# Ordering the reuse of the per-group edge-scalar tile in the Vector engine's edge loop of a raw-Bass GNN + MoE kernel

A Trainium2 kernel in raw Bass, reviewed for correctness before it was run.

## The reference

~~~python
import numpy as np
import jax
import jax.numpy as jnp
def _softmax(x, axis=-1):
    return jax.nn.softmax(x, axis=axis)
def _gelu(x):
    return jax.nn.gelu(x, approximate=True)
def _silu(x):
    return jax.nn.silu(x)
def _sigmoid(x):
    return jax.nn.sigmoid(x)
def _layernorm(x, axis=-1, eps=1e-05):
    m = jnp.mean(x, axis=axis, keepdims=True)
    v = jnp.var(x, axis=axis, keepdims=True)
    return (x - m) / jnp.sqrt(v + eps)
def _scatter_add(tgt, idx, src, axis=0):
    return tgt.at[idx].add(src)
def _segment_sum(src, seg, n):
    return jax.ops.segment_sum(src, seg, n)
kernel_name = 'mk_gnn_ffn_d1_gnn_r8_458abf'
def setup_inputs(seed: int=0):
    np.random.seed(seed)
    _w = jnp.asarray
    def _rec_inputs():
        import jax
        import jax.numpy as jnp
        _gk = jax.random.key(seed)
        x = -7.329e-05 + 0.9999 * jax.random.normal(jax.random.fold_in(_gk, 1), (1250, 512), jnp.float32)
        _s = jax.random.randint(jax.random.fold_in(_gk, 2), (20000,), 0, 1250, jnp.int32)
        _d = jax.random.randint(jax.random.fold_in(_gk, 3), (20000,), 0, 1250, jnp.int32)
        _loop = jnp.arange(1250, dtype=jnp.int32)
        src = jnp.concatenate([_s, _d, _loop])
        dst = jnp.concatenate([_d, _s, _loop])
        _o = jnp.argsort(dst, stable=True)
        src = src[_o]
        dst = dst[_o]
        edge_weight = jax.random.uniform(jax.random.fold_in(_gk, 12), (41250,), jnp.float32, 0.0, 0.999998)
        return (x, src, dst, edge_weight)
    x, src, dst, edge_weight = _rec_inputs()
    def _L0_gnn_setup():
        import jax, jax.numpy as jnp
        import numpy as np
        N = 12500
        E = 100000
        IN_FEATS = 512
        N_HIDDEN = 128
        key = jax.random.key(seed)
        k1, k2, k3, k4, k5, k6 = jax.random.split(key, 6)
        inputs = jax.random.normal(k1, (N, IN_FEATS), dtype=jnp.float32)
        edge_index = jax.random.randint(k2, (2, E), 0, N, dtype=jnp.int64)
        edge_attr = jax.random.uniform(k3, (E,), dtype=jnp.float32)
        s_gcn = jnp.sqrt(6.0 / (IN_FEATS + N_HIDDEN)).astype(jnp.float32)
        W_gcn = jax.random.uniform(k4, (IN_FEATS, N_HIDDEN), dtype=jnp.float32, minval=-s_gcn, maxval=s_gcn)
        b_gcn = jnp.zeros((N_HIDDEN,), dtype=jnp.float32)
        s_fc = jnp.sqrt(6.0 / (N_HIDDEN + IN_FEATS)).astype(jnp.float32)
        W_fc = jax.random.uniform(k5, (IN_FEATS, N_HIDDEN), dtype=jnp.float32, minval=-s_fc, maxval=s_fc)
        b_fc = jax.random.uniform(k6, (IN_FEATS,), dtype=jnp.float32, minval=-1.0 / np.sqrt(N_HIDDEN), maxval=1.0 / np.sqrt(N_HIDDEN))
        return {'inputs': inputs, 'edge_index': edge_index, 'edge_attr': edge_attr, 'W_gcn': W_gcn, 'b_gcn': b_gcn, 'W_fc': W_fc, 'b_fc': b_fc}
    _L0_gnn_all = _L0_gnn_setup()
    _L0_gnn_in = {k: v for k, v in _L0_gnn_all.items() if k in ('W_gcn', 'b_gcn', 'W_fc', 'b_fc')}
    del _L0_gnn_all
    def _L0_ffn_setup():
        import jax, jax.numpy as jnp
        import numpy as np
        B, T, D, F, E, TOP_K = (8, 512, 512, 256, 8, 2)
        def _moe_forward(x, Wr, W1, W2):
            b, t, d = x.shape
            e = Wr.shape[1]
            xf = x.reshape(-1, d)
            n = xf.shape[0]
            logits = xf @ Wr
            probs = jax.nn.softmax(logits, axis=-1)
            w, idx = jax.lax.top_k(probs, TOP_K)
            w = w.astype(xf.dtype)
            gates = jnp.zeros((n, e), xf.dtype).at[jnp.arange(n)[:, None], idx].add(w)
            def body(acc, expert):
                w1, w2, g = expert
                h = jax.nn.gelu(xf @ w1, approximate=False)
                return (acc + g[:, None] * (h @ w2), None)
            out, _ = jax.lax.scan(body, jnp.zeros_like(xf), (W1, W2, gates.T))
            return out.reshape(b, t, d)
        key = jax.random.key(seed)
        k1, k2, k3, k4 = jax.random.split(key, 4)
        x = jax.random.normal(k1, (B, T, D), jnp.float32)
        Wr = jax.random.normal(k2, (D, E), jnp.float32) * (1.0 / np.sqrt(D))
        W1 = jax.random.normal(k3, (E, D, F), jnp.float32) * (1.0 / np.sqrt(D))
        W2 = jax.random.normal(k4, (E, F, D), jnp.float32) * (1.0 / np.sqrt(F))
        return {'x': x, 'Wr': Wr, 'W1': W1, 'W2': W2}
    _L0_ffn_all = _L0_ffn_setup()
    _L0_ffn_in = {k: v for k, v in _L0_ffn_all.items() if k in ('Wr', 'W1', 'W2')}
    del _L0_ffn_all
    return {'x': x, 'src': src, 'dst': dst, 'edge_weight': edge_weight, 'L0_gnn_W_gcn': _L0_gnn_in['W_gcn'], 'L0_gnn_b_gcn': _L0_gnn_in['b_gcn'], 'L0_gnn_W_fc': _L0_gnn_in['W_fc'], 'L0_gnn_b_fc': _L0_gnn_in['b_fc'], 'L0_ffn_Wr': _L0_ffn_in['Wr'], 'L0_ffn_W1': _L0_ffn_in['W1'], 'L0_ffn_W2': _L0_ffn_in['W2']}
def reference(x, src, dst, edge_weight, L0_gnn_W_gcn, L0_gnn_b_gcn, L0_gnn_W_fc, L0_gnn_b_fc, L0_ffn_Wr, L0_ffn_W1, L0_ffn_W2):
    import jax
    import jax.numpy as jnp
    def _L0_gnn_ref(inputs, edge_index, edge_attr, W_gcn, b_gcn, W_fc, b_fc):
        import jax, jax.numpy as jnp
        import numpy as np
        N = 12500
        E = 100000
        IN_FEATS = 512
        N_HIDDEN = 128
        x = inputs @ W_gcn
        src, dst = (edge_index[0], edge_index[1])
        msg = x[src] * edge_attr[:, None]
        h = jax.ops.segment_sum(msg, dst, num_segments=inputs.shape[0]) + b_gcn
        return h @ W_fc.T + b_fc
    def _L0_ffn_ref(x, Wr, W1, W2):
        import jax, jax.numpy as jnp
        import numpy as np
        B, T, D, F, E, TOP_K = (8, 512, 512, 256, 8, 2)
        def _moe_forward(x, Wr, W1, W2):
            b, t, d = x.shape
            e = Wr.shape[1]
            xf = x.reshape(-1, d)
            n = xf.shape[0]
            logits = xf @ Wr
            probs = jax.nn.softmax(logits, axis=-1)
            w, idx = jax.lax.top_k(probs, TOP_K)
            w = w.astype(xf.dtype)
            gates = jnp.zeros((n, e), xf.dtype).at[jnp.arange(n)[:, None], idx].add(w)
            def body(acc, expert):
                w1, w2, g = expert
                h = jax.nn.gelu(xf @ w1, approximate=False)
                return (acc + g[:, None] * (h @ w2), None)
            out, _ = jax.lax.scan(body, jnp.zeros_like(xf), (W1, W2, gates.T))
            return out.reshape(b, t, d)
        return _moe_forward(x, Wr, W1, W2)
    edge_index = jnp.stack([src, dst])
    x = x + _L0_gnn_ref(_layernorm(x, axis=-1), edge_index, edge_weight, L0_gnn_W_gcn, L0_gnn_b_gcn, L0_gnn_W_fc, L0_gnn_b_fc)
    x = x + _L0_ffn_ref(_layernorm(x, axis=-1)[None], L0_ffn_Wr, L0_ffn_W1, L0_ffn_W2)[0]
    return x
_drawn_inputs = setup_inputs
def setup_inputs(seed=0):
    import zlib
    import numpy as np
    out = dict(_drawn_inputs(seed))
    spreads = {'L0_gnn_b_gcn': (0.0, 0.297)}
    factors = {'L0_gnn_b_fc': 2.87}
    for name, (base, spread) in spreads.items():
        noise = np.random.default_rng([zlib.crc32(name.encode()), seed]).standard_normal(out[name].shape)
        drawn = base * np.exp(spread * noise) if base else spread * noise
        out[name] = jnp.asarray(drawn.astype(out[name].dtype))
    for name, factor in factors.items():
        out[name] = (out[name] * factor).astype(out[name].dtype)
    return out
~~~

## The kernel before

This version failed with a data race:

~~~text
RaceCondition: Single-core race (core 0)
WRITE(group_sc) without proper synchronization with prior op READ(group_sc) which is DVE instruction #137, but this WRITE is only synchronized with DVE instructions through #136.
Prior Instruction I-1212 : DVE TensorScalarPtr wait:S[adjacency_product]>=1 out=[dt.bfloat16@one_src_set:[[1024, 128], [1, 128]]] in=[dt.bfloat16@iota_b_set:[[128, 128], [1, 128]], dt.float32@group_sc_set+24:[[80, 128], [1, 1]]] op0=AluOpType.is_equal reverse0=False op1=AluOpType.bypass reverse1=False apply_transpose=False is_tensor_scalar_addr=False is_scalar_tensor_tensor=False is_tensor_tensor_scan=False negate_second_output=False 
Current Instruction I-1252 : DVE TensorCopy out=[dt.float32@group_sc_set:[[80, 128], [1, 80]]] in=[dt.float32@edge_sc_set+16:[[1680, 128], [336, 5], [1, 16]]]  update:S[vector_step]++1
~~~

~~~python
from contextlib import ExitStack
import numpy as np
import concourse.bass as bass
from concourse import mybir
ALU = mybir.AluOpType
ACT = mybir.ActivationFunctionType
AX = mybir.AxisListType
F32 = mybir.dt.float32
F16 = mybir.dt.float16
BF16 = mybir.dt.bfloat16
I32 = mybir.dt.int32
P = 128
NODES, DIM, HID = 1250, 512, 128
EDGES = 41250
EXPERTS, FFN = 8, 256
EPS = 1e-5
KD = DIM // P
KF = FFN // P
TILES = -(-NODES // P)
LAST_ROWS = NODES - (TILES - 1) * P
PAD_NODES = TILES * P
GROUP = 16
GROUPS = 7
CHUNKS = 3
CT = GROUP * GROUPS
SPAN = P // GROUP
KEYS = TILES * SPAN
assert CT * CHUNKS * P >= EDGES and CT <= P
FULL_TILES = EDGES // P
REST = EDGES - FULL_TILES * P
LAST_FULL = FULL_TILES - 2 * CT
STEP = GROUP * P * NODES // EDGES
SLACK = 28
CHUNK_STEP = STEP * GROUPS
WINDOW = (GROUPS - 1) * STEP + P
assert WINDOW <= 512
HCOLS = (CHUNKS - 1) * CHUNK_STEP + WINDOW
NODE_TILES = [(0, 3), (3, 3), (6, 4)]
for _c, (_a, _n) in enumerate(NODE_TILES[:-1]):
    assert (_a + _n) * P <= (_c + 1) * CHUNK_STEP - SLACK
MAXT = max(n for _, n in NODE_TILES)
WS = 256.0
QUAD = 4
RING = 8
C_ID = 0
C_IOTA = C_ID + P
C_REP = C_IOTA + P
C_MASK = C_REP + P
C_START = C_MASK + GROUPS
C_DL = C_START + CHUNKS
C_LT = C_DL + 1
C_SEL = C_LT + EXPERTS * EXPERTS
NCONST = C_SEL + EXPERTS * P
def constants():
    c = np.zeros((P, NCONST), np.float32)
    p = np.arange(P)
    c[:, C_ID:C_ID + P] = np.eye(P)
    c[:, C_IOTA:C_IOTA + P] = p[None, :]
    c[:CT, C_REP:C_REP + P] = (p[:CT, None] % GROUP) == (p[None, :] // SPAN)
    c[:CT, C_MASK:C_MASK + GROUPS] = (p[:CT, None] // GROUP) == np.arange(GROUPS)[None, :]
    c[:CT, C_START:C_START + CHUNKS] = (p[:CT, None] // GROUP) * STEP + np.arange(CHUNKS)[None, :] * CHUNK_STEP - SLACK
    c[:, C_DL] = p % SPAN
    i = np.arange(EXPERTS)
    c[:, C_LT:C_LT + 64] = (i[None, :] < i[:, None]).astype(np.float32).reshape(1, 64)
    sel = (p[:3 * EXPERTS, None] % EXPERTS) == i[None, :]
    c[:3 * EXPERTS, C_SEL:] = np.repeat(sel, P, axis=1)
    return c
def gnn_moe_kernel(nc, x, src, dst, ew, w_gcn, b_gcn, w_fc, b_fc, w_r, w1, w2, const, out):
    ctx = ExitStack()
    with ctx:
        def sb(name, shape, dt=F32):
            return ctx.enter_context(nc.sbuf_tensor(name, shape, dt))
        def sem(name):
            return ctx.enter_context(nc.semaphore(name))
        cst = sb("cst", [P, NCONST])
        xs = sb("xs", [P, TILES, DIM])
        src_i = sb("src_i", [CT, CHUNKS, P], I32)
        dst_i = sb("dst_i", [CT, CHUNKS, P], I32)
        w_row = sb("w_row", [CT, CHUNKS, P])
        lo_i = sb("lo_i", [CT, CHUNKS, P], I32)
        hi_i = sb("hi_i", [CT, CHUNKS, P], I32)
        dl = sb("dl", [CT, CHUNKS, P])
        rel = sb("rel", [CT, CHUNKS, P])
        clip = sb("clip", [CT, CHUNKS, P])
        ok_span = sb("ok_span", [CT, CHUNKS, P])
        ok_win = sb("ok_win", [CT, CHUNKS, P])
        ROW_KEY, ROW_LO, ROW_W = range(3)
        rows = sb("rows", [CT, 3, CHUNKS, P])
        w_slow = sb("w_slow", [CT, CHUNKS, P])
        start_rel = sb("start_rel", [CT, CHUNKS])
        start_sel = sb("start_sel", [CT, CHUNKS, GROUPS])
        bad = sb("bad", [P, 1])
        bad_row = sb("bad_row", [1, 2])
        flag = sb("flag", [1, 1], I32)
        NSC = 5
        edge_sc = sb("edge_sc", [P, NSC, CHUNKS * CT])
        w_hi16 = sb("w_hi16", [P, 2, CT], BF16)
        group_sc = sb("group_sc", [P, NSC, GROUP])
        dval = sb("dval", [P, CHUNKS * GROUPS])
        iota_b = sb("iota_b", [P, P], BF16)
        one_src = sb("one_src", [P, RING, P], BF16)
        one_key = sb("one_key", [P, RING, 3, KEYS], BF16)
        adj = sb("adj", [P, TILES, GROUP * SPAN])
        part_h = sb("part_h", [P, HID])
        one_dst = sb("one_dst", [P, P])
        hT = sb("hT", [P, HCOLS])
        wg = sb("wg", [P, KD, HID])
        wfc = sb("wfc", [P, KD, HID])
        wfcT = sb("wfcT", [P, DIM])
        bg = sb("bg", [P, 1])
        bfc = sb("bfc", [1, DIM])
        wr = sb("wr", [P, KD, EXPERTS])
        wr_h = sb("wr_h", [P, 2, KD, EXPERTS], F16)
        xg = sb("xg", [P, TILES, HID])
        stats = sb("stats", [P, 6])
        mv = sb("mv", [P, MAXT, 2])
        std = sb("std", [P, MAXT])
        rstd = sb("rstd", [P, MAXT])
        nmr = sb("nmr", [P, MAXT])
        xn = sb("xn", [P, 2, DIM])
        xT = sb("xT", [P, KD, P])
        xT_h = sb("xT_h", [P, 2, KD, MAXT * P], F16)
        stage = sb("stage", [P, 2, KD * FFN])
        w1_h = sb("w1_h", [P, EXPERTS, 2, KD, FFN], F16)
        w2_h = sb("w2_h", [P, EXPERTS, 2, KF, DIM], F16)
        sel_b = sb("sel_b", [3 * EXPERTS, EXPERTS * P], BF16)
        lg = sb("lg", [P, MAXT, EXPERTS])
        mx = sb("mx", [P, MAXT])
        pr = sb("pr", [P, MAXT, EXPERTS])
        sm = sb("sm", [P, MAXT])
        cmp_gt = sb("cmp_gt", [P, MAXT, EXPERTS, EXPERTS])
        cmp_eq = sb("cmp_eq", [P, MAXT, EXPERTS, EXPERTS])
        rank = sb("rank", [P, MAXT, EXPERTS])
        g_b = sb("g_b", [P, 3, MAXT, EXPERTS], BF16)
        g_f = sb("g_f", [P, MAXT, 3, EXPERTS])
        gT = sb("gT", [3 * EXPERTS, MAXT * P], BF16)
        moe_f = sb("moe_f", [P, 2, KF, MAXT * P])
        act_o = moe_f[:, 0, :, :]
        hg = moe_f[:, 1, :, :]
        hg_h = sb("hg_h", [P, 2, KF, MAXT * P], F16)
        res = sb("res", [P, 2, DIM])
        ident = cst[:, C_ID:C_ID + P]
        iota = cst[:, C_IOTA:C_IOTA + P]
        bank = [ctx.enter_context(nc.psum_tensor(f"bank{i}", [P, 512], F32)) for i in range(8)]
        Y = bank[0:4]
        HPRE = bank[4:6]
        ADJ = bank[0:2]
        MIX = bank[6]
        HT = bank[7]
        s_const, s_edges, s_x, s_w, s_out = sem("const_in"), sem("edges_in"), sem("x_in"), sem("w_in"), sem("out_done")
        s_pad = sem("pads_cleared")
        s_stage = [sem("stage_in0"), sem("stage_in1")]
        s_split = sem("expert_weights_split")
        s_scaled = sem("expert_weights_scaled")
        s_whi = sem("expert_weights_high")
        dv = sem("vector_step")
        ac = sem("scalar_step")
        s_rows = sem("edge_rows_ready")
        s_edgeT = sem("edge_rows_transposed")
        s_edgesc = sem("edge_scalars_ready")
        s_badT = sem("bad_transposed")
        s_flag = sem("flag_ready")
        s_dval = sem("window_rows_ready")
        s_mv = sem("norm_stats_ready")
        s_std = sem("norm_std_ready")
        s_rstd = sem("norm_scale_ready")
        s_xn = sem("normalised_ready")
        s_xnT = sem("normalised_transposed")
        s_xT = sem("transposed_copied")
        s_xg_ps = sem("xg_product")
        s_xg = sem("xg_ready")
        s_wfcT_ps = sem("wfc_transposed")
        s_wfcT = sem("wfc_ready")
        s_bfc_ps = sem("bfc_broadcast")
        s_xb = sem("x_plus_bias")
        s_one = sem("one_hots_ready")
        s_adj_ps = sem("adjacency_product")
        s_adj = sem("adjacency_copied")
        s_agg_ps = sem("aggregate_product")
        s_agg = sem("aggregate_copied")
        s_odst = sem("window_one_hot_ready")
        s_comb = sem("window_product")
        s_hT = sem("aggregate_added")
        s_fc = sem("fc_product")
        s_x2 = sem("x_plus_graph_layer")
        s_xh = sem("transposed_high")
        s_xl = sem("transposed_low")
        s_lg = sem("logits_product")
        s_sub = sem("logits_less_max")
        s_exp = sem("exp_ready")
        s_gf = sem("gates_ready")
        s_gT_ps = sem("gates_transposed")
        s_gT = sem("gates_rows_ready")
        s_gb = sem("gates_broadcast")
        s_h = sem("hidden_product")
        s_gelu = sem("gelu_ready")
        s_hg = sem("gated_ready")
        s_hh = sem("gated_high")
        s_hl = sem("gated_low")
        s_y = sem("expert_sum")
        s_res = sem("result_ready")
        s_prep = sem("constants_cast")
        s_slowT = sem("slow_transposed")
        s_slow_sc = sem("slow_scalars")
        s_slow_v = sem("slow_operand_ready")
        s_slow_p = sem("slow_product_ready")
        s_slow_add = sem("slow_added")
        s_slow_iota = sem("slow_iota")
        slow_sc = sb("slow_sc", [P, 3, CHUNKS * CT])
        slow_f = sb("slow_f", [CT, 2, CHUNKS, P])
        slow_gw = sb("slow_gw", [P, HID])
        slow_one = sb("slow_one", [P, PAD_NODES])
        slow_iota = adj[:, :, :].rearrange("p b n -> p (b n)")
        slow_turn = moe_f[:, :, :, :].rearrange("p a k n -> p (a k n)")[:, 0:PAD_NODES]
        block = ctx.enter_context(nc.Block())
        def edge_view(a, t0, n):
            return a[t0 * P:(t0 + n) * P].rearrange("(t e) -> t e", e=P)
        EDGE_DMAS = 3 * (CHUNKS + 1)
        W_DMAS = 5
        @block.sync
        def _(sp):
            sp.dma_start(cst[:, :], const[:, :]).then_inc(s_const, 16)
            sp.wait_ge(s_pad, 1)
            for a, t in ((src, src_i), (dst, dst_i), (ew, w_row)):
                for c in range(CHUNKS):
                    n = CT if c < CHUNKS - 1 else LAST_FULL
                    sp.dma_start(t[0:n, c, :], edge_view(a, c * CT, n)).then_inc(s_edges, 16)
                sp.dma_start(t[LAST_FULL:LAST_FULL + 1, CHUNKS - 1, 0:REST],
                             a[FULL_TILES * P:EDGES].rearrange("(t e) -> t e", t=1)).then_inc(s_edges, 16)
            sp.dma_start(wg[:, :, :], w_gcn.rearrange("(k p) h -> p k h", p=P)).then_inc(s_w, 16)
            sp.dma_start(wfc[:, :, :], w_fc.rearrange("(k p) h -> p k h", p=P)).then_inc(s_w, 16)
            sp.dma_start(bg[:, :], b_gcn.rearrange("(p a) -> p a", a=1)).then_inc(s_w, 16)
            sp.dma_start(bfc[:, :], b_fc.rearrange("(a n) -> a n", a=1)).then_inc(s_w, 16)
            sp.dma_start(wr[:, :, :], w_r.rearrange("(k p) e -> p k e", p=P)).then_inc(s_w, 16)
            for n in range(2 * EXPERTS):
                e = n // 2
                if n >= 2:
                    sp.wait_ge(s_split, n - 1)
                w = w1[e].rearrange("(k p) f -> p k f", p=P) if n % 2 == 0 else w2[e].rearrange("(k p) d -> p k d", p=P)
                sp.dma_start(stage[:, n % 2, :].rearrange("p (k f) -> p k f", k=KD if n % 2 == 0 else KF), w)\
                  .then_inc(s_stage[n % 2], 16)
        def results(eng):
            for t in range(TILES):
                eng.wait_ge(s_res, t + 1)
                r = P if t < TILES - 1 else LAST_ROWS
                eng.dma_start(out[t * P:t * P + r, :], res[0:r, t % 2, :]).then_inc(s_out, 16)
            eng.wait_ge(s_out, 16 * TILES)
        @block.gpsimd
        def _(pool):
            for t in (src_i, dst_i):
                pool.memset(t[96:CT, CHUNKS - 1, :], 0)
            pool.memset(w_row[96:CT, CHUNKS - 1, :], 0.0).then_inc(s_pad, 1)
            pool.memset(xs[96:P, TILES - 1, :], 0.0).then_inc(s_pad, 1)
            pool.wait_ge(s_pad, 2)
            for a, b in ((0, 3), (3, 6), (6, TILES - 1)):
                pool.dma_start(xs[:, a:b, :], x[a * P:b * P, :].rearrange("(t p) d -> p t d", p=P)).then_inc(s_x, 16)
            pool.dma_start(xs[0:LAST_ROWS, TILES - 1, :], x[(TILES - 1) * P:NODES, :]).then_inc(s_x, 16)
            for n in range(2 * EXPERTS):
                pool.wait_ge(s_stage[n % 2], 16 * (n // 2 + 1))
                pool.tensor_scalar(stage[:, n % 2, :], stage[:, n % 2, :], WS, None, ALU.mult).then_inc(s_scaled, 1)
                pool.wait_ge(s_scaled, n + 1)
                pool.wait_ge(s_whi, n + 1)
                dest = (w1_h if n % 2 == 0 else w2_h)[:, n // 2, :, :, :].rearrange("p s k f -> p s (k f)")
                pool.tensor_tensor(dest[:, 1, :], stage[:, n % 2, :], dest[:, 0, :], ALU.subtract).then_inc(s_split, 1)
            results(pool)
        @block.scalar
        def _(act):
            def split_high(n):
                act.wait_ge(s_scaled, n + 1)
                dest = (w1_h if n % 2 == 0 else w2_h)[:, n // 2, :, :, :].rearrange("p s k f -> p s (k f)")
                act.activation(dest[:, 0, :], stage[:, n % 2, :], ACT.Copy).then_inc(s_whi, 1)
            for t in range(TILES):
                act.wait_ge(s_mv, t + 1)
                act.activation(std[:, t % MAXT:t % MAXT + 1], mv[:, t % MAXT, 1:2], ACT.Sqrt).then_inc(s_std, 1)
                act.wait_ge(s_rstd, t + 1)
                if t >= 2:
                    act.wait_ge(s_xnT, t - 1)
                act.activation(xn[:, t % 2, :], xs[:, t, :], ACT.Identity, bias=nmr[:, t % MAXT:t % MAXT + 1],
                               scale=rstd[:, t % MAXT:t % MAXT + 1]).then_inc(s_xn, 1)
                act.wait_ge(s_xnT, t + 1)
                if t >= 1:
                    act.wait_ge(s_xg_ps, t)
                act.activation(xT[:, :, :], bank[t % 2][:, :].rearrange("p (k n) -> p k n", k=KD), ACT.Copy)\
                   .then_inc(s_xT, 1)
                act.wait_ge(s_xg_ps, t + 1)
                act.activation(xg[:, t, :], bank[2 + t % 2][:, 0:HID], ACT.Copy).then_inc(s_xg, 1)
            for n in range(2 * EXPERTS):
                split_high(n)
            def edge_group(c, j):
                g = c * GROUPS + j
                for i in range(GROUP // QUAD):
                    act.wait_ge(s_adj_ps, g * (GROUP // QUAD) + i + 1)
                    o = adj[:, :, QUAD * i * SPAN:QUAD * (i + 1) * SPAN].rearrange("p b (t s) -> p t b s", t=QUAD)
                    act.activation(o, ADJ[i % 2][:, 0:QUAD * KEYS].rearrange("p (t b s) -> p t b s", t=QUAD, s=SPAN),
                                   ACT.Copy).then_inc(s_adj, 1)
                act.wait_ge(s_agg_ps, g + 1)
                act.activation(part_h[:, :], MIX[:, 0:HID], ACT.Copy).then_inc(s_agg, 1)
            def prepare(c):
                a, n = NODE_TILES[c]
                for t in range(a, a + n):
                    act.wait_ge(s_mv, TILES + t + 1)
                    act.activation(std[:, t - a:t - a + 1], mv[:, t - a, 1:2], ACT.Sqrt).then_inc(s_std, 1)
                    act.wait_ge(s_rstd, TILES + t + 1)
                    act.wait_ge(s_xnT, TILES + t - 1)
                    act.activation(xn[:, t % 2, :], xs[:, t, :], ACT.Identity, bias=nmr[:, t - a:t - a + 1],
                                   scale=rstd[:, t - a:t - a + 1]).then_inc(s_xn, 1)
                    act.wait_ge(s_xnT, TILES + t + 1)
                    act.activation(xT_h[:, 0, :, (t - a) * P:(t - a + 1) * P],
                                   HPRE[t % 2][:, :].rearrange("p (k n) -> p k n", k=KD), ACT.Copy).then_inc(s_xh, 1)
                act.wait_ge(s_sub, c + 1)
                act.activation(pr[:, 0:n, :], lg[:, 0:n, :], ACT.Exp).then_inc(s_exp, 1)
            def expert(c, e):
                a, n = NODE_TILES[c]
                w = n * P
                for f in range(KF):
                    k = (c * EXPERTS + e) * KF + f
                    act.wait_ge(s_h, k + 1)
                    if k >= KF:
                        act.wait_ge(s_hg, k - KF + 1)
                    act.activation(act_o[:, f, 0:w], HPRE[f][:, 0:w], ACT.Gelu, scale=1.0 / WS).then_inc(s_gelu, 1)
                    act.wait_ge(s_hg, k + 1)
                    if k >= KF:
                        act.wait_ge(s_y, c * EXPERTS + e)
                    act.activation(hg_h[:, 0, f, 0:w], hg[:, f, 0:w], ACT.Copy).then_inc(s_hh, 1)
            for c in range(CHUNKS):
                for j in range(GROUPS):
                    edge_group(c, j)
                prepare(c)
                for e in range(EXPERTS):
                    expert(c, e)
        @block.vector
        def _(dve):
            steps = [0]
            def step(ins):
                steps[0] += 1
                ins.then_inc(dv, 1)
                dve.wait_ge(dv, steps[0])
            dve.wait_ge(s_edges, 16 * EDGE_DMAS)
            dve.wait_ge(s_const, 16)
            dve.wait_ge(s_pad, 1)
            dve.tensor_scalar(lo_i[:, :, :], src_i[:, :, :], P - 1, None, ALU.bitwise_and)
            dve.tensor_scalar(hi_i[:, :, :], src_i[:, :, :], 7, None, ALU.logical_shift_right)
            dve.tensor_tensor(dl[:, :, :], dst_i[:, :, :], dst_i[:, :, 0:1].broadcast_to([CT, CHUNKS, P]), ALU.subtract)
            starts = cst[0:CT, C_START:C_START + CHUNKS]
            dve.tensor_tensor(rel[:, :, :], dst_i[:, :, :],
                              starts.rearrange("p (c o) -> p c o", o=1).broadcast_to([CT, CHUNKS, P]), ALU.subtract)
            step(dve.tensor_tensor(start_rel[:, :], dst_i[:, :, 0], starts, ALU.subtract))
            dve.tensor_copy(rows[:, ROW_LO, :, :], lo_i[:, :, :])
            dve.scalar_tensor_tensor(out=rows[:, ROW_KEY, :, :], in0=hi_i[:, :, :], scalar=float(SPAN),
                                     in1=dl[:, :, :], op0=ALU.mult, op1=ALU.add)
            step(dve.tensor_scalar(clip[:, :, :], dl[:, :, :], 0.0, float(SPAN - 1), ALU.max, ALU.min))
            step(dve.tensor_tensor(ok_span[:, :, :], clip[:, :, :], dl[:, :, :], ALU.is_equal))
            step(dve.tensor_scalar(clip[:, :, :], rel[:, :, :], 0.0, float(P - 1), ALU.max, ALU.min))
            step(dve.tensor_tensor(ok_win[:, :, :], clip[:, :, :], rel[:, :, :], ALU.is_equal))
            step(dve.tensor_tensor(ok_span[:, :, :], ok_span[:, :, :], ok_win[:, :, :], ALU.mult))
            step(dve.tensor_tensor(rows[:, ROW_W, :, :], w_row[:, :, :], ok_span[:, :, :], ALU.mult))
            dve.tensor_tensor(start_sel[:, :, :],
                              start_rel[:, :].rearrange("p (c o) -> p c o", o=1).broadcast_to([CT, CHUNKS, GROUPS]),
                              cst[0:CT, C_MASK:C_MASK + GROUPS].rearrange("p (o j) -> p o j", o=1)
                              .broadcast_to([CT, CHUNKS, GROUPS]), ALU.mult)
            dve.memset(bad[:, :], 0.0)
            step(dve.tensor_tensor(w_slow[:, :, :], w_row[:, :, :], rows[:, ROW_W, :, :], ALU.subtract))
            dve.tensor_reduce(bad[0:CT, :], w_slow[:, :, :], AX.XY, ALU.max, apply_absolute_value=True)\
               .then_inc(s_rows, 1)
            dve.tensor_copy(iota_b[:, :], iota)
            dve.tensor_copy(sel_b[:, :], cst[0:3 * EXPERTS, C_SEL:C_SEL + EXPERTS * P])
            dve.wait_ge(s_w, 16 * W_DMAS)
            step(dve.tensor_scalar(wr_h[:, 0, :, :], wr[:, :, :], WS, None, ALU.mult))
            dve.scalar_tensor_tensor(out=wr_h[:, 1, :, :], in0=wr[:, :, :], scalar=WS, in1=wr_h[:, 0, :, :],
                                     op0=ALU.mult, op1=ALU.subtract)
            step(dve.memset(hT[:, :], 0.0))
            dve.tensor_scalar(hT[:, :], hT[:, :], bg[:, 0:1], None, ALU.add).then_inc(s_prep, 1)
            dve.wait_ge(s_badT, 1)
            step(dve.tensor_reduce(bad_row[:, 0:1], bank[6][0:1, 0:P], AX.X, ALU.max))
            step(dve.tensor_scalar(bad_row[:, 1:2], bad_row[:, 0:1], 0.0, None, ALU.is_gt))
            dve.tensor_copy(flag[:, :], bad_row[:, 1:2]).then_inc(s_flag, 1)
            dve.wait_ge(s_edgeT, CHUNKS + 1)
            dve.tensor_scalar(dval[:, :], bank[7][:, 0:CHUNKS * GROUPS], cst[:, C_DL:C_DL + 1], None, ALU.add)\
               .then_inc(s_dval, 1)
            for c in range(CHUNKS):
                col = slice(c * CT, (c + 1) * CT)
                step(dve.tensor_copy(edge_sc[:, 0:3, col],
                                     bank[3 + c][:, 0:3 * CT].rearrange("p (a t) -> p a t", a=3)))
                step(dve.tensor_copy(w_hi16[:, 0, :], edge_sc[:, 2, col]))
                step(dve.tensor_tensor(edge_sc[:, 3, col], edge_sc[:, 2, col], w_hi16[:, 0, :], ALU.subtract))
                step(dve.tensor_copy(w_hi16[:, 1, :], edge_sc[:, 3, col]))
                dve.tensor_tensor(edge_sc[:, 4, col], edge_sc[:, 3, col], w_hi16[:, 1, :], ALU.subtract)\
                   .then_inc(s_edgesc, 1)
            def norm_stats(t, slot, xt):
                step(dve.bn_stats(stats[:, :], xt))
                step(dve.bn_aggr(mv[:, slot, :], stats[:, :]))
                dve.tensor_scalar(mv[:, slot, 1:2], mv[:, slot, 1:2], EPS, None, ALU.add).then_inc(s_mv, 1)
                dve.wait_ge(s_std, t + 1)
                step(dve.reciprocal(rstd[:, slot:slot + 1], std[:, slot:slot + 1]))
                dve.scalar_tensor_tensor(out=nmr[:, slot:slot + 1], in0=mv[:, slot, 0:1], scalar=-1.0,
                                         in1=rstd[:, slot:slot + 1], op0=ALU.mult, op1=ALU.mult).then_inc(s_rstd, 1)
            dve.wait_ge(s_x, 64)
            for t in range(TILES):
                if t >= MAXT:
                    dve.wait_ge(s_xn, t - MAXT + 1)
                norm_stats(t, t % MAXT, xs[:, t, :])
            dve.wait_ge(s_bfc_ps, 1)
            dve.wait_ge(s_xn, TILES)
            for t in range(TILES):
                dve.tensor_tensor(xs[:, t, :], xs[:, t, :], bank[7][:, :], ALU.add).then_inc(s_xb, 1)
            dve.wait_ge(s_wfcT_ps, 1)
            dve.tensor_copy(wfcT[:, :], bank[6][:, :]).then_inc(s_wfcT, 1)
            slow = dve.value_load(flag[0:1, 0:1], min_val=0, max_val=1)
            with dve.If(slow > 0):
                dve.tensor_copy(slow_f[:, 0, :, :], src_i[:, :, :])
                dve.tensor_copy(slow_f[:, 1, :, :], dst_i[:, :, :]).then_inc(s_slow_sc, 1)
                dve.wait_ge(s_slowT, 1)
                for c in range(CHUNKS):
                    dve.tensor_copy(slow_sc[:, :, c * CT:(c + 1) * CT],
                                    bank[c][:, 0:3 * CT].rearrange("p (a t) -> p a t", a=3)).then_inc(s_slow_sc, 1)
                dve.wait_ge(s_slow_sc, 1 + CHUNKS)
                for b in range(TILES):
                    ins = dve.tensor_scalar(slow_iota[:, b * P:(b + 1) * P], iota, float(b * P), None, ALU.add)
                ins.then_inc(s_slow_iota, 1)
                dve.wait_ge(s_slow_iota, 1)
                with dve.Fori(0, FULL_TILES + 1) as t:
                    dve.tensor_scalar(slow_one[:, :], slow_iota, slow_sc[:, 0, bass.ds(t, 1)], None,
                                      ALU.is_equal).then_inc(s_slow_v, 1)
                    dve.wait_ge(s_slow_p, t * 3 + 1)
                    for b in range(3):
                        w = min(512, PAD_NODES - 512 * b)
                        dve.tensor_copy(slow_turn[:, 512 * b:512 * b + w], bank[3 + b][:, 0:w])
                    dve.tensor_scalar(slow_one[:, :], slow_iota, slow_sc[:, 1, bass.ds(t, 1)], None,
                                      ALU.is_equal).then_inc(s_slow_v, 1)
                    dve.wait_ge(s_slow_p, t * 3 + 2)
                    dve.tensor_scalar(slow_gw[:, :], bank[2][:, 0:HID], slow_sc[:, 2, bass.ds(t, 1)], None,
                                      ALU.mult).then_inc(s_slow_v, 1)
                    dve.wait_ge(s_slow_p, t * 3 + 3)
                    for b in range(3):
                        w = min(512, PAD_NODES - 512 * b)
                        ins = dve.tensor_tensor(hT[:, SLACK + 512 * b:SLACK + 512 * b + w], bank[3 + b][:, 0:w],
                                                hT[:, SLACK + 512 * b:SLACK + 512 * b + w], ALU.add)
                    ins.then_inc(s_slow_add, 1)
                    dve.wait_ge(s_slow_add, t + 1)
            dve.end_ifs()
            def edge_group(c, j):
                g = c * GROUPS + j
                if j == 0:
                    dve.wait_ge(s_edgesc, c + 1)
                step(dve.tensor_copy(group_sc[:, :, :],
                                     edge_sc[:, :, g * GROUP:(g + 1) * GROUP]))
                for i in range(GROUP):
                    t = g * GROUP + i
                    if t >= RING:
                        dve.wait_ge(s_adj_ps, (t - RING) // QUAD + 1)
                    r = i % RING
                    dve.tensor_scalar(one_src[:, r, :], iota_b[:, :], group_sc[:, 1, i:i + 1], None, ALU.is_equal)
                    for k in range(3):
                        ins = dve.tensor_scalar(one_key[:, r, k, :], iota_b[:, 0:KEYS], group_sc[:, 0, i:i + 1],
                                                group_sc[:, 2 + k, i:i + 1], ALU.is_equal, ALU.mult)
                    ins.then_inc(s_one, 1)
                if g >= 1:
                    dve.wait_ge(s_comb, g)
                dve.tensor_scalar(one_dst[:, :], iota, dval[:, g:g + 1], None, ALU.is_equal).then_inc(s_odst, 1)
            def add_chunk(c):
                dve.wait_ge(s_comb, (c + 1) * GROUPS)
                cols = slice(c * CHUNK_STEP, c * CHUNK_STEP + WINDOW)
                dve.tensor_tensor(hT[:, cols], HT[:, 0:WINDOW], hT[:, cols], ALU.add).then_inc(s_hT, 1)
                dve.wait_ge(s_hT, c + 1)
            def prepare(c):
                a, n = NODE_TILES[c]
                for t in range(a, a + n):
                    dve.wait_ge(s_fc, t + 1)
                    step(dve.tensor_tensor(xs[:, t, :], Y[t % 2][:, :], xs[:, t, :], ALU.add))
                    norm_stats(TILES + t, t - a, xs[:, t, :])
                    dve.wait_ge(s_xh, t + 1)
                    dve.tensor_tensor(xT_h[:, 1, :, (t - a) * P:(t - a + 1) * P],
                                      HPRE[t % 2][:, :].rearrange("p (k n) -> p k n", k=KD),
                                      xT_h[:, 0, :, (t - a) * P:(t - a + 1) * P], ALU.subtract).then_inc(s_xl, 1)
                dve.wait_ge(s_lg, c + 1)
                def along(t2, inner):
                    return t2.rearrange("p (n o) -> p n o", o=1).broadcast_to([P, n, inner])
                L = MIX[:, 0:n * EXPERTS].rearrange("p (n e) -> p n e", n=n)
                step(dve.tensor_reduce(mx[:, 0:n], L, AX.X, ALU.max))
                step(dve.tensor_tensor(lg[:, 0:n, :], L, along(mx[:, 0:n], EXPERTS), ALU.subtract))
                dve.tensor_scalar(lg[:, 0:n, :], lg[:, 0:n, :], 1.0 / WS, None, ALU.mult).then_inc(s_sub, 1)
                dve.wait_ge(s_exp, c + 1)
                step(dve.tensor_reduce(sm[:, 0:n], pr[:, 0:n, :], AX.X, ALU.add))
                step(dve.reciprocal(sm[:, 0:n], sm[:, 0:n]))
                step(dve.tensor_tensor(pr[:, 0:n, :], pr[:, 0:n, :], along(sm[:, 0:n], EXPERTS), ALU.mult))
                pj = pr[:, 0:n, :].rearrange("p n (o j) -> p n o j", o=1).broadcast_to([P, n, EXPERTS, EXPERTS])
                pi = pr[:, 0:n, :].rearrange("p n (i o) -> p n i o", o=1).broadcast_to([P, n, EXPERTS, EXPERTS])
                lt = cst[:, C_LT:C_LT + 64].rearrange("p (o i j) -> p o i j", o=1, i=EXPERTS)\
                    .broadcast_to([P, n, EXPERTS, EXPERTS])
                dve.tensor_tensor(cmp_gt[:, 0:n, :, :], pj, pi, ALU.is_gt)
                step(dve.tensor_tensor(cmp_eq[:, 0:n, :, :], pj, pi, ALU.is_equal))
                step(dve.tensor_tensor(cmp_eq[:, 0:n, :, :], cmp_eq[:, 0:n, :, :], lt, ALU.mult))
                step(dve.tensor_tensor(cmp_gt[:, 0:n, :, :], cmp_gt[:, 0:n, :, :], cmp_eq[:, 0:n, :, :], ALU.add))
                step(dve.tensor_reduce(rank[:, 0:n, :], cmp_gt[:, 0:n, :, :], AX.X, ALU.add))
                step(dve.tensor_scalar(rank[:, 0:n, :], rank[:, 0:n, :], 1.5, None, ALU.is_lt))
                step(dve.tensor_tensor(pr[:, 0:n, :], pr[:, 0:n, :], rank[:, 0:n, :], ALU.mult))
                for k in range(3):
                    step(dve.tensor_copy(g_b[:, k, 0:n, :], pr[:, 0:n, :]))
                    if k == 0 and c:
                        dve.wait_ge(s_gT_ps, c)
                    ins = dve.tensor_copy(g_f[:, 0:n, k, :], g_b[:, k, 0:n, :])
                    if k < 2:
                        step(dve.tensor_tensor(pr[:, 0:n, :], pr[:, 0:n, :], g_b[:, k, 0:n, :], ALU.subtract))
                ins.then_inc(s_gf, 1)
                dve.wait_ge(s_gT_ps, c + 1)
                dve.tensor_copy(gT[:, 0:n * P], HT[0:3 * EXPERTS, 0:n * P]).then_inc(s_gT, 1)
            def expert(c, e):
                a, n = NODE_TILES[c]
                w = n * P
                G = Y[3] if n < MAXT else MIX
                for f in range(KF):
                    k = (c * EXPERTS + e) * KF + f
                    dve.wait_ge(s_gelu, k + 1)
                    dve.wait_ge(s_gb, c * EXPERTS + e + 1)
                    if k >= KF:
                        dve.wait_ge(s_hh, k - KF + 1)
                        dve.wait_ge(s_hl, k - KF + 1)
                    dve.tensor_tensor(hg[:, f, 0:w], act_o[:, f, 0:w], G[:, 0:w], ALU.mult).then_inc(s_hg, 1)
                for f in range(KF):
                    k = (c * EXPERTS + e) * KF + f
                    dve.wait_ge(s_hh, k + 1)
                    dve.tensor_tensor(hg_h[:, 1, f, 0:w], hg[:, f, 0:w], hg_h[:, 0, f, 0:w],
                                      ALU.subtract).then_inc(s_hl, 1)
            def finish(c):
                a, n = NODE_TILES[c]
                dve.wait_ge(s_y, (c + 1) * EXPERTS)
                for t in range(a, a + n):
                    if t >= 2:
                        dve.wait_ge(s_out, 16 * (t - 1))
                    dve.scalar_tensor_tensor(out=res[:, t % 2, :], in0=Y[t - a][:, :], scalar=1.0 / WS,
                                             in1=xs[:, t, :], op0=ALU.mult, op1=ALU.add).then_inc(s_res, 1)
            for c in range(CHUNKS):
                for j in range(GROUPS):
                    edge_group(c, j)
                add_chunk(c)
                prepare(c)
                for e in range(EXPERTS):
                    expert(c, e)
                finish(c)
        @block.tensor
        def _(pe):
            pe.wait_ge(s_const, 16)
            pe.wait_ge(s_rows, 1)
            pe.transpose(bank[6][0:1, 0:P], bad[:, 0:1], ident).then_inc(s_badT, 1)
            for c in range(CHUNKS):
                for a in range(3):
                    ins = pe.transpose(bank[3 + c][:, a * CT:(a + 1) * CT], rows[:, a, c, :], cst[0:CT, C_ID:C_ID + CT])
                ins.then_inc(s_edgeT, 1)
            pe.matmul(bank[7][:, 0:CHUNKS * GROUPS], cst[0:CT, C_REP:C_REP + P],
                      start_sel[:, :, :].rearrange("p c j -> p (c j)"), start=True, stop=True).then_inc(s_edgeT, 1)
            pe.wait_ge(s_w, 16 * W_DMAS)
            for t in range(TILES):
                pe.wait_ge(s_xn, t + 1)
                if t >= 2:
                    pe.wait_ge(s_xT, t - 1)
                for k in range(KD):
                    ins = pe.transpose(bank[t % 2][:, k * P:(k + 1) * P], xn[:, t % 2, k * P:(k + 1) * P], ident)
                ins.then_inc(s_xnT, 1)
                pe.wait_ge(s_xT, t + 1)
                if t >= 2:
                    pe.wait_ge(s_xg, t - 1)
                if t == 1:
                    pe.wait_ge(s_edgesc, 1)
                for k in range(KD):
                    ins = pe.matmul(bank[2 + t % 2][:, 0:HID], xT[:, k, :], wg[:, k, :], start=(k == 0), stop=(k == KD - 1))
                ins.then_inc(s_xg_ps, 1)
            pe.wait_ge(s_dval, 1)
            pe.matmul(bank[7][:, :], ones_row(cst), bfc[:, :],
                      start=True, stop=True).then_inc(s_bfc_ps, 1)
            pe.wait_ge(s_flag, 1)
            for k in range(KD):
                ins = pe.transpose(bank[6][:, k * P:(k + 1) * P], wfc[:, k, :], ident)
            ins.then_inc(s_wfcT_ps, 1)
            slow = pe.value_load(flag[0:1, 0:1], min_val=0, max_val=1)
            with pe.If(slow > 0):
                pe.wait_ge(s_slow_sc, 1)
                pe.wait_ge(s_xg, TILES)
                for c in range(CHUNKS):
                    for a in range(3):
                        row = slow_f[:, a, c, :] if a < 2 else w_slow[:, c, :]
                        ins = pe.transpose(bank[c][:, a * CT:(a + 1) * CT], row, cst[0:CT, C_ID:C_ID + CT])
                ins.then_inc(s_slowT, 1)
                pe.wait_ge(s_slow_sc, 1 + CHUNKS)
                with pe.Fori(0, FULL_TILES + 1) as t:
                    pe.wait_ge(s_slow_v, t * 3 + 1)
                    pe.wait_ge(s_slow_add, t)
                    for b in range(TILES):
                        ins = pe.transpose(bank[3 + b // 4][:, (b % 4) * P:(b % 4 + 1) * P],
                                           slow_one[:, b * P:(b + 1) * P], ident)
                    ins.then_inc(s_slow_p, 1)
                    pe.wait_ge(s_slow_v, t * 3 + 2)
                    for b in range(TILES):
                        ins = pe.matmul(bank[2][:, 0:HID], slow_turn[:, b * P:(b + 1) * P], xg[:, b, :],
                                        start=(b == 0), stop=(b == TILES - 1))
                    ins.then_inc(s_slow_p, 1)
                    pe.wait_ge(s_slow_v, t * 3 + 3)
                    for b in range(3):
                        w = min(512, PAD_NODES - 512 * b)
                        ins = pe.matmul(bank[3 + b][:, 0:w], slow_gw[:, :], slow_one[:, 512 * b:512 * b + w],
                                        start=True, stop=True)
                    ins.then_inc(s_slow_p, 1)
                pe.wait_ge(s_slow_add, FULL_TILES + 1)
            pe.end_ifs()
            pe.wait_ge(s_xg, TILES)
            pe.wait_ge(s_wfcT, 1)
            pe.wait_ge(s_xb, TILES)
            pe.wait_ge(s_prep, 1)
            def edge_group(c, j):
                g = c * GROUPS + j
                for i in range(GROUP):
                    t = g * GROUP + i
                    pe.wait_ge(s_one, t + 1)
                    if i % QUAD == 0 and t >= 2 * QUAD:
                        pe.wait_ge(s_adj, t // QUAD - 1)
                    o = ADJ[i // QUAD % 2][:, i % QUAD * KEYS:(i % QUAD + 1) * KEYS]
                    for k in range(3):
                        ins = pe.matmul(o, one_src[:, i % RING, :], one_key[:, i % RING, k, :],
                                        start=(k == 0), stop=(k == 2))
                    if i % QUAD == QUAD - 1:
                        ins.then_inc(s_adj_ps, 1)
                pe.wait_ge(s_adj, (g + 1) * (GROUP // QUAD))
                if g >= 1:
                    pe.wait_ge(s_agg, g)
                for b in range(TILES):
                    ins = pe.matmul(MIX[:, 0:HID], adj[:, b, :], xg[:, b, :], start=(b == 0), stop=(b == TILES - 1))
                ins.then_inc(s_agg_ps, 1)
                pe.wait_ge(s_agg, g + 1)
                pe.wait_ge(s_odst, g + 1)
                pe.matmul(HT[:, j * STEP:j * STEP + P], part_h[:, :], one_dst[:, :], start=(j == 0),
                          stop=(j == GROUPS - 1), skip_group_check=True).then_inc(s_comb, 1)
            def prepare(c):
                a, n = NODE_TILES[c]
                pe.wait_ge(s_hT, c + 1)
                if c:
                    pe.wait_ge(s_res, a)
                for t in range(a, a + n):
                    if t >= a + 2:
                        pe.wait_ge(s_xl, t - 1)
                    pe.matmul(Y[t % 2][:, :], hT[:, SLACK + t * P:SLACK + (t + 1) * P], wfcT[:, :],
                              start=True, stop=True).then_inc(s_fc, 1)
                    pe.wait_ge(s_xn, TILES + t + 1)
                    if t >= a + 2:
                        pe.wait_ge(s_xh, t - 1)
                    for k in range(KD):
                        ins = pe.transpose(HPRE[t % 2][:, k * P:(k + 1) * P], xn[:, t % 2, k * P:(k + 1) * P], ident)
                    ins.then_inc(s_xnT, 1)
                pe.wait_ge(s_xl, a + n)
                for t in range(n):
                    terms = [(x_h, w_h, k) for x_h, w_h in ((0, 0), (0, 1), (1, 0)) for k in range(KD)]
                    for m, (x_h, w_h, k) in enumerate(terms):
                        ins = pe.matmul(MIX[:, t * EXPERTS:(t + 1) * EXPERTS], xT_h[:, x_h, k, t * P:(t + 1) * P],
                                        wr_h[:, w_h, k, :], start=(m == 0), stop=(m == len(terms) - 1))
                ins.then_inc(s_lg, 1)
                pe.wait_ge(s_gf, c + 1)
                for t in range(n):
                    ins = pe.transpose(HT[0:3 * EXPERTS, t * P:(t + 1) * P],
                                       g_f[:, t, :, :].rearrange("p k e -> p (k e)"), ident)
                ins.then_inc(s_gT_ps, 1)
                pe.wait_ge(s_gT, c + 1)
            def expert(c, e):
                a, n = NODE_TILES[c]
                w = n * P
                G = Y[3] if n < MAXT else MIX
                q = c * EXPERTS + e
                if q:
                    pe.wait_ge(s_hg, q * KF)
                pe.matmul(G[:, 0:w], sel_b[:, e * P:(e + 1) * P], gT[:, 0:w], start=True, stop=True).then_inc(s_gb, 1)
                for f in range(KF):
                    if q:
                        pe.wait_ge(s_gelu, (q - 1) * KF + f + 1)
                    terms = [(w_h, x_h, k) for w_h, x_h in ((0, 0), (0, 1), (1, 0)) for k in range(KD)]
                    for m, (w_h, x_h, k) in enumerate(terms):
                        ins = pe.matmul(HPRE[f][:, 0:w], w1_h[:, e, w_h, k, f * P:(f + 1) * P], xT_h[:, x_h, k, 0:w],
                                        start=(m == 0), stop=(m == len(terms) - 1))
                    ins.then_inc(s_h, 1)
                pe.wait_ge(s_hl, (q + 1) * KF)
                pe.wait_ge(s_hh, (q + 1) * KF)
                for t in range(n):
                    terms = [(h_h, w_h, k) for k in range(KF) for h_h, w_h in ((0, 0), (0, 1), (1, 0))]
                    for m, (h_h, w_h, k) in enumerate(terms):
                        ins = pe.matmul(Y[t][:, :], hg_h[:, h_h, k, t * P:(t + 1) * P], w2_h[:, e, w_h, k, :],
                                        start=(e == 0 and m == 0), stop=(e == EXPERTS - 1 and m == len(terms) - 1),
                                        skip_group_check=True)
                ins.then_inc(s_y, 1)
            for c in range(CHUNKS):
                if c:
                    pe.wait_ge(s_res, NODE_TILES[c][0])
                for j in range(GROUPS):
                    edge_group(c, j)
                prepare(c)
                if c == 0:
                    pe.wait_ge(s_split, 2 * EXPERTS)
                for e in range(EXPERTS):
                    expert(c, e)
def ones_row(cst):
    return cst[0:1, C_SEL:C_SEL + P]
_INS = ["x", "src", "dst", "edge_weight", "L0_gnn_W_gcn", "L0_gnn_b_gcn", "L0_gnn_W_fc", "L0_gnn_b_fc",
        "L0_ffn_Wr", "L0_ffn_W1", "L0_ffn_W2"]
def kernel(**inputs):
    import concourse.bacc as bacc
    from concourse.bass_utils import run_bass_kernel_spmd
    nc = bacc.Bacc("TRN2", target_bir_lowering=False, num_devices=1)
    arrays, args = {}, []
    for name in _INS:
        a = np.ascontiguousarray(inputs[name])
        arrays[f"in_{name}"] = a
        args.append(nc.dram_tensor(f"in_{name}", a.shape, mybir.dt.from_np(a.dtype), kind="ExternalInput").ap())
    arrays["in_constants"] = constants()
    args.append(nc.dram_tensor("in_constants", (P, NCONST), F32, kind="ExternalInput").ap())
    out = nc.dram_tensor("out", (NODES, DIM), F32, kind="ExternalOutput").ap()
    gnn_moe_kernel(nc, *args, out)
    r = run_bass_kernel_spmd(nc, [arrays], core_ids=[0])
    return r.results[0]["out"]
~~~

## The change

The Vector engine copies sixteen tiles' worth of edge scalars into `group_sc` and then builds source and key one-hots from it, reading columns of it as per-partition scalars. From the second group on, the change makes the engine wait on `s_one`, the semaphore its own one-hot instructions raise, until all sixteen tiles of the previous group are finished. Only then does it overwrite `group_sc` for the next group. The rest of the pipeline (aggregation, FC layer, layernorm, routing, experts) stays as it was.

~~~diff
--- before.py
+++ after.py
@@ -441,8 +441,10 @@
             def edge_group(c, j):
                 g = c * GROUPS + j
                 if j == 0:
                     dve.wait_ge(s_edgesc, c + 1)
+                if g:
+                    dve.wait_ge(s_one, g * GROUP)
                 step(dve.tensor_copy(group_sc[:, :, :],
                                      edge_sc[:, :, g * GROUP:(g + 1) * GROUP]))
                 for i in range(GROUP):
                     t = g * GROUP + i
~~~

## The check

The check is the build for the chip, then a run in the instruction-level simulator with its race detector on. The run must end, and the outputs must be finite and agree with the reference within bounds. The ways it can end:

A. it passes
B. a data race: two accesses to the same memory (SBUF, PSUM or DRAM) that nothing orders, a PSUM bank conflict among them
C. a semaphore race: a wait that different increments can meet, or an increment or clear that is not ordered with a wait and can change what the wait sees
D. deadlock or hang: instructions wait on each other for ever, whether the build finds the cycle, the simulator stops, or the run times out
E. NaN or inf turns up in an output or on the way
F. wrong values: finite, but they differ from the reference by more than the check allows
G. a read of memory that was never written or still holds another tile's data, or an access out of bounds
H. the build refuses the kernel: no space, an operand or instruction that the hardware rules do not allow, or a check of the builder such as low-precision accumulation
I. the chip stops the program with an error

## The review, before the run

**The reported race.** The old report names the read at `group_sc+24`, which is row 1, i=8. The last ring wait of a group, `s_adj_ps >= (t - RING) // QUAD + 1` at i=15, covers only tiles 0..7, so reads from i=8 on were unordered.

`s_one` is raised once per tile, on the k=2 `one_key` instruction. After group g-1 it stands at exactly 16g, and the new wait asks for `g * GROUP`. That covers all readers. Only DVE raises `s_one`, and the producers precede the wait in program order, so there is no cycle and no ambiguity. `step` still orders the copy before its readers.

**Edge loop, all 21 groups.**
- `one_src`/`one_key`: the slot for tile t is rewritten once the quad of t-8 is counted in `s_adj_ps`. Safe.
- `ADJ` banks: PE waits `s_adj >= t // QUAD - 1`, so quad q-2 is evacuated. Four quads per group keep bank parity. Safe.
- `adj`: ACT ends each group on `s_agg_ps >= g+1`, so PE has read it before the next group writes. Safe.
- `part_h`: `s_agg_ps` for group g follows the HT matmul of g-1 in PE order. Safe.
- `one_dst`: `s_comb >= g`. Safe.
- `HT`: STEP=62, windows overlap, WINDOW=500. Only j=0 has `start`; later windows add where bits are set and overwrite elsewhere, as the Trainium skill's "PSUM — Partial Sum Buffer" describes. All 500 columns are written before `add_chunk` reads them.
- `hT`: chunk reads are 28..412, 412..796 and 796..1308. Later adds start at 434 and 868, so finished columns stay untouched.

**Bank reuse across phases.** For c≥1, PE waits `s_res` for 3 then 6 before writing ADJ (=Y[0:2]). In `prepare`, `s_xl >= t-1` frees both Y and HPRE two tiles back. G is Y[3] while n=3 and MIX when n=4, so it never meets an accumulating Y bank. Its rewrite waits `s_hg >= q*KF`.

**Expert loop.**
- `act_o` is guarded by `s_hg`, and `hg` by `s_hh` and `s_hl`.
- `hg_h[0]` is guarded by `s_y >= q`.
- `hg_h[1]` is ordered through PE → `s_y` → ACT → `s_hh`, and also through `s_gb`.
- DVE's read of its own `hg` is ordered through `s_hg` → ACT → `s_hh`.

**Norm and routing.** `stats`, `mv`, `rstd` and `pr` are stepped or crossed by `s_std`, `s_xn`, `s_exp`. `g_f` reuse waits `s_gT_ps >= c`. The handshake `s_fc`→`s_mv`→`s_std`→`s_rstd`→`s_xn`→`s_xnT`→`s_xh`→`s_xl` has no cycle.

**Weights.** `stage` has one semaphore per slot, and SP waits `s_split >= n-1`. PE waits for all 16 splits before the first expert.

**Values.** 41250 = 322·128 + 34, giving LAST_FULL=98; pads are zeroed from partition 96. A tile spans about four nodes against SPAN=8. The window leaves 28 nodes below and about 38 above, against a drift of a few nodes, so `flag` should be 0. The three bf16 weight parts and the fp16 hi/lo products keep near-fp32 accuracy. Top-2 ties go to the lower index, as in the reference. Pad rows give var 0 plus EPS in the first layernorm, which is finite.

**Least trusted place.** `res` and `s_out` in `finish`. At t=2, `dve.wait_ge(s_out, 16 * (t - 1))` waits for 16 while stores 0 and 1 may both be in flight on one semaphore. The skill's "DMA: Bandwidth & Descriptors" warns that a later DMA's engine increments can fill such a count. `stage` avoids this with two semaphores; `res` does not. Both stores come from the Pool queue in order, so a checker that counts whole completions in queue order accepts it. A stricter one would report it as C, or as B on `res`. The earlier run stopped before reaching this code.

The build had already reached the simulator, and the change adds only a wait, so H is remote.

A 0.61, B 0.11, C 0.16, D 0.02, E 0.01, F 0.05, G 0.02, H 0.01, I 0.01

Forecast: A

## The result

The version failed with a semaphore race.

~~~text
SemaphoreRace: DVE (I-1960) waits for semaphore $104 out_done >= 16, which can be met by Pool (I-193) (incremented it to 16) and also by Pool (I-195) (incremented it to 32): on hardware the wait may pass after either.
~~~

## The repair

A later version passed the same check. Against the failing version:

~~~diff
--- before.py
+++ after.py
@@ -147,7 +147,8 @@
         ADJ = bank[0:2]
         MIX = bank[6]
         HT = bank[7]
-        s_const, s_edges, s_x, s_w, s_out = sem("const_in"), sem("edges_in"), sem("x_in"), sem("w_in"), sem("out_done")
+        s_const, s_edges, s_x, s_w = sem("const_in"), sem("edges_in"), sem("x_in"), sem("w_in")
+        s_out = [sem("out_done0"), sem("out_done1")]
         s_pad = sem("pads_cleared")
         s_stage = [sem("stage_in0"), sem("stage_in1")]
         s_split = sem("expert_weights_split")
@@ -243,8 +244,9 @@
             for t in range(TILES):
                 eng.wait_ge(s_res, t + 1)
                 r = P if t < TILES - 1 else LAST_ROWS
-                eng.dma_start(out[t * P:t * P + r, :], res[0:r, t % 2, :]).then_inc(s_out, 16)
-            eng.wait_ge(s_out, 16 * TILES)
+                eng.dma_start(out[t * P:t * P + r, :], res[0:r, t % 2, :]).then_inc(s_out[t % 2], 16)
+            for i in range(2):
+                eng.wait_ge(s_out[i], 16 * (TILES // 2))
         @block.gpsimd
         def _(pool):
             for t in (src_i, dst_i):
@@ -528,7 +530,7 @@
                 dve.wait_ge(s_y, (c + 1) * EXPERTS)
                 for t in range(a, a + n):
                     if t >= 2:
-                        dve.wait_ge(s_out, 16 * (t - 1))
+                        dve.wait_ge(s_out[t % 2], 16 * (t // 2))
                     dve.scalar_tensor_tensor(out=res[:, t % 2, :], in0=Y[t - a][:, :], scalar=1.0 / WS,
                                              in1=xs[:, t, :], op0=ALU.mult, op1=ALU.add).then_inc(s_res, 1)
             for c in range(CHUNKS):
~~~

## Why

**The fault.** The stores of `res` share one semaphore while two of them may be in flight. Pool's loop in `results` does `eng.wait_ge(s_res, t + 1)`, then `eng.dma_start(out[t * P:t * P + r, :], res[0:r, t % 2, :]).then_inc(s_out, 16)`. It never waits for a store before it issues the next one.

On the Vector engine, `finish` guards the reuse of a `res` slot with `dve.wait_ge(s_out, 16 * (t - 1))` for t >= 2. That count is meant to say that stores 0 to t-2 are done. While two stores may be in flight, a count on their shared semaphore only says how many increments arrived, not whose they were.

**How the message comes about.** For t = 2 to 9 the Vector waits ask for 16, 32, up to 128. The reported value 16 is therefore the wait at t = 2.

1. `NODE_TILES[0]` is `(0, 3)`, so `finish(0)` runs t = 0, 1 and 2 in a row. Trips 0 and 1 skip the `s_out` wait and raise `s_res` to 2.
2. Pool may then issue stores 0 and 1. Store 2 needs `s_res >= 3`, which the Vector engine raises only after the wait at t = 2. So exactly two stores can be outstanding there.
3. Each adds 16, taking `out_done` to 16 and then to 32. No line orders the second increment after the wait, so either one can meet `>= 16`. Those are the two Pool instructions in the message.

The wait needs store 0, because the next instruction overwrites `res[:, 0, :]`, which store 0 reads. Store 1 reads the other slot, so its increments are not the ones this wait needs.

The later waits have the same form. At t = 3 the count is 32, while stores 0, 1 and 2 may all have been issued. The run stopped at the first, so it does not show what the checker would say about the others.

**The repair.** `s_out` becomes two semaphores, and the store raises `s_out[t % 2]`. The Vector wait becomes `dve.wait_ge(s_out[t % 2], 16 * (t // 2))`. At t = 2 it asks `s_out[0] >= 16`, and only store 0 can have raised that semaphore. At t = 4 it asks `s_out[0] >= 32`. Store 0 was already waited for at t = 2, before store 2 could be issued, and store 4 cannot be issued until trip 4 has passed its wait. So each semaphore has at most one store outstanding at each wait, and one increment can meet it.

This is a cure, since the count now identifies the store that reads the slot about to be rewritten. The later version passed the whole check.

The other lines follow from it. The declaration is split, and Pool's closing wait becomes one per slot with `16 * (TILES // 2)`, which is 80 for five stores each. The old closing wait on `16 * TILES` was sound, because it asked for every increment there is.

**What is unrelated.** The change under review, `dve.wait_ge(s_one, g * GROUP)`, neither caused nor touched this fault. The store and wait lines stood in the version before, whose run stopped earlier at the overwrite of `group_sc`. The repair keeps the `s_one` lines and passes, so they do settle the old race in this check.

## On a chip

Yes, harm is possible. The Trainium skill's "DMA: Bandwidth & Descriptors" says the 16 SDMA engines finish independently, and that two DMAs in flight on one semaphore can fill a count before the earlier one has fully landed. The Vector engine could then overwrite `res[:, 0, :]` while store 0 is still reading it and put tile 2's data into rows of tile 0 of the output; this was not run on a chip.

## The review in hindsight

The review found the fault and then forecast A. Under "Least trusted place" it names the line, the value 16 at t=2, the two stores in flight and the skill page's warning, and it notes that `stage` already uses two semaphores.

The step that went wrong is: "Both stores come from the Pool queue in order, so a checker that counts whole completions in queue order accepts it." The forecast rested on a checker of that kind, with nothing printed behind it, although the review's next sentences allow that a stricter one would report C.

The code gives no order between whole stores. Between two stores, `results` waits only on `s_res`, never on `s_out`, and trips 0 and 1 raise `s_res` to 2 before the wait at t = 2, so store 1's increment is unordered with the Vector wait. The skill page it cited says a wait on a shared semaphore can pass early.

The review was right that "The earlier run stopped before reaching this code", which meant the earlier report was no evidence for these lines. It also closed the `s_one` change correctly.

## What to carry to other kernels

For each DMA semaphore, count how many transfers can be outstanding when a wait runs. If the wait asks for less than the sum of what may have been issued, and nothing orders the increments of those transfers, another transfer may meet it, and issuing from one queue does not prevent that. A semaphore for each in-flight buffer slot, or a wait for the full total, are the remedies to consider; with a semaphore per slot, check as well that no second transfer on it can be outstanding when a wait runs. After a repair of an early failure, review the later code afresh, because a run that stopped early says nothing about it.
